# A change to a kernel

A Trainium2 kernel in raw Bass. Each change is traced through the code before it is run; then its result is given, and at the end why.

## The inputs

From the reference program:

~~~python
kernel_name = 'mk_conv_preact_d2_conv_nhwc64_2f6f09'
~~~

The reference program's inputs, by name, type and shape:

~~~text
x: float32 [1, 512, 512, 64]
L0_conv_sequence_mask: int32 [1, 512]
L0_conv_norm_w: float32 [64]
L0_conv_norm_b: float32 [64]
L0_conv_left_w: float32 [64, 64]
L0_conv_left_b: float32 [64]
L0_conv_right_w: float32 [64, 64]
L0_conv_right_b: float32 [64]
L0_conv_lgate_w: float32 [64, 64]
L0_conv_lgate_b: float32 [64]
L0_conv_rgate_w: float32 [64, 64]
L0_conv_rgate_b: float32 [64]
L0_conv_ogate_w: float32 [64, 64]
L0_conv_ogate_b: float32 [64]
L0_conv_onorm_w: float32 [64]
L0_conv_onorm_b: float32 [64]
L0_conv_out_w: float32 [64, 64]
L0_conv_out_b: float32 [64]
L1_conv_w_real: float32 [64, 64, 12, 12]
L1_conv_w_imag: float32 [64, 64, 12, 12]
~~~

## The kernel

This version passes the check below. Parts that the changes do not touch are left out, as marked.

~~~python
from contextlib import ExitStack
import numpy as np
import concourse.bass as bass
from concourse import mybir
F32 = mybir.dt.float32
F32R = mybir.dt.float32r
I32 = mybir.dt.int32
ALU = mybir.AluOpType
ACT = mybir.ActivationFunctionType
AX = mybir.AxisListType
P = 128
L = 512
C = 64
G = 32
CG = C // G
MODES = 12
M2 = 2 * MODES
TOK = L * L
TR = 8
NT = L // TR
UN = TR // 2
WT = L // P
# ... lines 23 to 30 stand in the diff
TG = 4
GW = RG * H
BG = 4
RING = 4
UB = 2 * BG
UNITS = L // 2
NBLK = UNITS // UB
LEAD = 16
def host_tables():
    pos = np.arange(L)[:, None] * np.arange(MODES)[None, :] * (2 * np.pi / L)
# ... lines 41 to 43 left out
    by_slot = fourier.reshape(P // RG, WS, M2)
    basis_rows = np.einsum("rs,ptm->rptsm", row, by_slot).reshape(P, WS, RG * M2).astype(np.float32)
# ... lines 46 to 48 left out
    inverse_columns = np.zeros((RG, P // RG, WS, RG, P // RG), np.float32)
    for r in range(RG):
        inverse_columns[r, :M2, :, r, :] = inverse.reshape(M2, P // RG, WS).transpose(0, 2, 1)
    pick = np.zeros((P, P), np.float32)
    pick[:4] = np.tile(np.kron(np.eye(2), np.ones((1, C))), (2, 1))
    half = np.arange(P) // C
    same = (half[:, None] == half[None, :]).astype(np.float32)
    centre = (np.eye(P) - same / C).astype(np.float32)
    group = np.arange(C) // CG
    pair = (group[:, None] == group[None, :]).astype(np.float32) / CG
    return {
# ... lines 60 to 64 left out
        "t_inverse_columns": inverse_columns.reshape(P, WS, P),
# ... lines 66 to 68 left out
class Tools:
    def __init__(self, nc, ctx, phase):
        self.nc, self.ctx, self.phase = nc, ctx, phase
    def sb(self, name, shape, dt=F32):
        return self.ctx.enter_context(self.nc.sbuf_tensor(f"{self.phase}_{name}", shape, dt))
    def ps(self, name, shape):
        n = int(np.prod(shape[1:]))
        banks = -(-n // 512)
        whole = self.ctx.enter_context(self.nc.psum_tensor(f"{self.phase}_{name}_ps", [shape[0], banks * 512], F32))
        view = whole[:, 0:n]
        if len(shape) == 2:
            return view
        names = "abcd"[:len(shape) - 1]
        return view.rearrange(f"p ({' '.join(names)}) -> p {' '.join(names)}", **dict(zip(names, shape[1:])))
    def sem(self, name):
        return self.ctx.enter_context(self.nc.semaphore(f"{self.phase}_{name}"))
def chained(eng, sem, start=0):
    n = [start]
    def link(instruction):
        n[0] += 1
        instruction.then_inc(sem, 1)
        eng.wait_ge(sem, n[0])
    return link
# ... lines 92 to 114 stand in the diff
        w_raw_bd = t.sb("w_raw_bd", [P, 5, P])
        w_full = t.sb("w_full", [P, 3, P])
        nw = t.sb("nw", [P, 1])
        nb = t.sb("nb", [P, 1])
        bias_in = t.sb("bias_in", [P, 5])
        centre = t.sb("centre", [P, P])
        onw = t.sb("onw", [P, 1])
        onb = t.sb("onb", [P, 1])
        out_b = t.sb("out_b", [P, 1])
        ow_bd = t.sb("ow_bd", [P, P])
# ... lines 125 to 133 left out
        rstd = t.sb("rstd", [P, G])
        scale = t.sb("scale", [P, G])
        shift = t.sb("shift", [P, G])
        root = t.sb("root", [P, G])
# ... lines 138 to 152 left out
        for i, n in enumerate(names):
            for h in range(2):
                loads.append((w_raw[h * C:(h + 1) * C, i, :], ins[f"L0_conv_{n}_w"]))
        for h in range(2):
            rows = slice(h * C, (h + 1) * C)
            def col(v):
                return v.rearrange("(c o) -> c o", o=1)
            loads.append((nw[rows, :], col(ins["L0_conv_norm_w"])))
            loads.append((nb[rows, :], col(ins["L0_conv_norm_b"])))
            loads.append((onw[rows, :], col(ins["L0_conv_onorm_w"])))
            loads.append((ow[rows, :], ins["L0_conv_out_w"]))
            loads.append((onb[rows, :], col(ins["L0_conv_onorm_b"])))
            loads.append((out_b[rows, :], col(ins["L0_conv_out_b"])))
            for i, n in enumerate(names):
                loads.append((bias_in[rows, i:i + 1], col(ins[f"L0_conv_{n}_b"])))
        loads.append((keep.basis_rows[:, :, :], tab["t_basis_rows"]))
        loads.append((pick[:, :], tab["t_pick"]))
        loads.append((mask_col[:, :], ins["L0_conv_sequence_mask"].rearrange("a (p t) -> (a p) t", t=WT)))
        loads.append((mask_row[:, :], ins["L0_conv_sequence_mask"]))
        loads.append((centre[:, :], tab["t_centre"]))
        loads.append((keep.ident[:, :], tab["t_ident"]))
        loads.append((keep.basis[:, :, :], tab["t_basis"]))
        loads.append((keep.pair[:, :], tab["t_pair"]))
# ... lines 176 to 187 stand in the diff
            pool.memset(ow_bd[:, :], 0.0).then_inc(pool_set, 1)
            pool.memset(keep.eps[:, :], EPS).then_inc(pool_set, 1)
            pool.memset(w_full[:, :, :], 0.0).then_inc(pool_set, 1)
            pool.memset(keep.w2_bd[:, :], 0.0).then_inc(pool_set, 1)
            pool.memset(ones_row[:, :], 1.0).then_inc(pool_set, 1)
            pool.memset(keep.ones[:, :], 1.0).then_inc(pool_set, 1)
            pool.memset(ones[:, :], 1.0 / P).then_inc(ones_set, 1)
        @block.scalar
        def _(act):
# ... lines 197 to 201 left out
        def _(pe):
            pe.wait_ge(loaded, DMA * len(loads))
            pe.wait_ge(scaled_ready, 1)
            pe.matmul(w_ps[:, :, :], centre[:, :], w_scaled[:, :, :], start=True, stop=True)
            pe.matmul(ow_ps[:, :], centre[:, :], ow_scaled[:, :], start=True, stop=True)
            pe.wait_ge(raw_ready, 1)
            for i in range(5):
                pe.matmul(b_ps[:, i:i + 1], w_raw_bd[:, i, :], nb[:, :], start=True, stop=True)
            pe.wait_ge(pool_set, 7)
            pe.matmul(c_ps[:, :], ow_bd[:, :], onb[:, :], start=True, stop=True)
            pe.wait_ge(row_ready, 1)
# ... lines 213 to 234 stand in the diff
            dve.tensor_scalar(w_scaled[:, :, :], w_raw[:, :, :], nw[:, 0:1], None, ALU.mult).then_inc(scaled_ready, 1)
            for h in range(2):
                rows = slice(h * C, (h + 1) * C)
                dve.tensor_copy(ow_bd[rows, h * C:(h + 1) * C], ow[rows, :])
                last = dve.tensor_copy(w_raw_bd[rows, :, h * C:(h + 1) * C], w_raw[rows, :, :])
            last.then_inc(raw_ready, 1)
            dve.tensor_copy(keep.pick[:, :], pick[:, :])
            dve.tensor_copy(maskf_row[:, :], mask_row[:, :]).then_inc(row_ready, 1)
            link(dve.tensor_copy(maskf_col[:, :], mask_col[:, :]))
            dve.tensor_tensor(keep.mask_sq[:, :], maskf_col[:, :], maskf_col[:, :], ALU.mult)
            dve.wait_ge(products, 1)
            for h in range(2):
                rows = slice(h * C, (h + 1) * C)
                dve.tensor_copy(w_full[rows, 2, h * C:(h + 1) * C], w_ps[rows, 4, :])
                dve.tensor_copy(keep.w2_bd[rows, h * C:(h + 1) * C], ow_ps[rows, :])
            for h in range(2):
                rows = slice(h * C, (h + 1) * C)
                dve.tensor_copy(w_full[:, 0, rows], w_ps[:, 2 * h, :])
                dve.tensor_copy(w_full[:, 1, rows], w_ps[:, 2 * h + 1, :])
                dve.tensor_tensor(keep.b_val[rows, :], b_ps[rows, 2 * h:2 * h + 1], bias_in[rows, 2 * h:2 * h + 1], ALU.add)
                dve.tensor_tensor(keep.b_gate[rows, :], b_ps[rows, 2 * h + 1:2 * h + 2],
                                  bias_in[rows, 2 * h + 1:2 * h + 2], ALU.add)
            dve.tensor_tensor(keep.b_out[:, :], b_ps[:, 4:5], bias_in[:, 4:5], ALU.add)
            dve.tensor_tensor(keep.c_col[:, :], c_ps[:, :], out_b[:, :], ALU.add)
            link(dve.tensor_copy(mask_wide[:, :], m_ps[:, :]))
            for i, (w_high, w_low) in enumerate((keep.w_val, keep.w_gate, keep.w_og)):
                link(dve.tensor_copy(w_high[:, :], w_full[:, i, :]))
                dve.tensor_tensor(w_low[:, :], w_full[:, i, :], w_high[:, :], ALU.subtract)
# ... lines 263 to 281 stand in the diff
            dve.tensor_copy(keep.gn_scale[:, :].rearrange("p (g e) -> p g e", e=CG),
                            scale[:, :].unsqueeze(2).to_broadcast([P, G, CG]))
            link(dve.scalar_tensor_tensor(out=shift[:, :], in0=mean0[:, :], scalar=-1.0, in1=scale[:, :],
                                          op0=ALU.mult, op1=ALU.mult))
            dve.tensor_copy(keep.gn_shift[:, :].rearrange("p (g e) -> p g e", e=CG),
                            shift[:, :].unsqueeze(2).to_broadcast([P, G, CG]))
# ... lines 288 to 294 stand in the diff
        low = [t.sb(f"low{k}", [P, L], F32R) for k in range(2)]
        sig = [t.sb(f"sig{k}", [P, 2 * L]) for k in range(2)]
        stats = [t.sb(f"stats{k}", [P, BG * WS // 2, 6]) for k in range(2)]
        half_var = [t.sb(f"half_var{k}", [P, BG * WS]) for k in range(2)]
        three_halves = t.sb("three_halves", [P, BG * WS])
        halved = t.sb("halved", [P, BG * WS], I32)
        guess = [t.sb(f"guess{k}", [P, BG * WS]) for k in range(2)]
        guess_sq = t.sb("guess_sq", [P, BG * WS])
        prod = t.sb("prod", [P, BG * WS])
        rest = t.sb("rest", [P, BG * WS])
# ... lines 305 to 309 left out
        x_loaded = [t.sem(f"x_loaded{k}") for k in range(RING)]
        lr_stored = [t.sem(f"lr_stored{k}") for k in range(RING)]
        g_stored = [t.sem(f"g_stored{k}") for k in range(RING)]
# ... lines 313 to 329 left out
        x_v = x.rearrange("a h w c -> (a h w c)").rearrange("(n g p f) -> n p g f", g=BG, p=P, f=WS * C)
        lr_v = lr_d.rearrange("s e (n r) j -> n s e (r j)", r=RG)
        g_v = gate_d.rearrange("e d (n r) j -> n (e d) (r j)", r=RG)
        block = ctx.enter_context(nc.Block())
        def units(eng, lead, slot):
            for u in range(-lead, 2 * UB * RING):
                slot(u, u % (UB * RING), 0)
            with eng.Fori(2, UNITS // (UB * RING) - 1) as j:
                for u in range(UB * RING):
                    slot(UB * RING * j + u, u, j)
            for u in range(UNITS - UB * RING, UNITS):
                slot(u, u % (UB * RING), UNITS // (UB * RING) - 1)
# ... lines 342 to 345 left out
        def at_least(eng, sem, value):
            if not (is_int(value) and value <= 0):
                eng.wait_ge(sem, value)
        def tile(m):
            m = m % (UB * RING)
            return xb[m // UB][:, m % UB // 2, WS // 2 * (m % 2):WS // 2 * (m % 2) + WS // 2, :]
        def tokens(m):
            m = m % UB
            return slice(WS // 2 * m, WS // 2 * m + WS // 2)
        def blocks_before(n, m, j, ahead):
            if is_int(n):
                return (n + ahead) // UB
            return RING * j + (m + ahead) // UB
        def rounds_before(n, m, j, ahead, size):
            if is_int(n):
                return (n + ahead) // size
            return (UB * RING // size) * j + (m + ahead) // size
        @block.sync
# ... lines 364 to 371 stand in the diff
                    group = rounds_before(n, m, j, 0, 2)
                    sp.wait_ge(gated, n + 1)
                    sp.dma_start(lr_v[group], lr[b][:, :, :]).then_inc(lr_stored[b], DMA)
                    sp.wait_ge(g_done, n + 1)
                    sp.dma_start(g_v[group], gout[b][:, :]).then_inc(g_stored[b], DMA)
                if m % UB == UB - 2:
                    k = blocks_before(n, m, j, 0) + RING
                    if not (is_int(k) and k >= NBLK):
                        sp.wait_ge(turned, n + 2)
                        load(k, m // UB)
            units(sp, 0, slot)
            for b in range(RING):
                sp.wait_ge(lr_stored[b], DMA * (L // RG // RING))
                sp.wait_ge(g_stored[b], DMA * (L // RG // RING))
        @block.gpsimd
        def _(pool):
            def shift(n, m):
                pool.wait_ge(scaled, n + 1)
                pool.tensor_tensor(tile(m), tile(m), keep.gn_shift[:, :].unsqueeze(1).to_broadcast([P, WS // 2, C]),
                                   ALU.add).then_inc(shifted, 1)
            def newton(k, b, step):
                done = 12 * k + 4 * step
                pool.wait_ge(small, 3 * k + 3)
                at_least(pool, root_step, done)
                pool.tensor_tensor(guess_sq[:, :], guess[b][:, :], guess[b][:, :], ALU.mult).then_inc(root_step, 1)
                pool.wait_ge(root_step, done + 1)
                pool.tensor_tensor(prod[:, :], guess_sq[:, :], half_var[b][:, :], ALU.mult).then_inc(root_step, 1)
                pool.wait_ge(root_step, done + 2)
                pool.tensor_tensor(rest[:, :], three_halves[:, :], prod[:, :], ALU.subtract).then_inc(root_step, 1)
                pool.wait_ge(root_step, done + 3)
                pool.tensor_tensor(guess[b][:, :], rest[:, :], guess[b][:, :], ALU.mult).then_inc(root_step, 1)
            def normalise(n, m, k):
                pool.wait_ge(root_step, 12 * k + 12)
                pool.wait_ge(measured, n + 1)
                root = guess[m // UB % 2][:, tokens(m)].unsqueeze(2).to_broadcast([P, WS // 2, C])
                pool.tensor_tensor(tile(m), tile(m), root, ALU.mult).then_inc(xn_ready, 1)
            def slot(n, m, j):
# ... lines 409 to 412 left out
                if (m + 5) % UB < 3:
                    if inside(n + 5):
                        newton(blocks_before(n, m, j, 5), (m + 5) // UB % 2, (m + 5) % UB)
# ... lines 416 to 419 left out
        def _(pe):
            def transposes(n, m):
                pe.wait_ge(xn_ready, n + 1)
                at_least(pe, low_ready, n - 1)
                for i in range(RG):
                    pair = tile(m)[:, 2 * i:2 * i + 2, :].rearrange("p t c -> p (t c)")
                    last = pe.transpose(x_ps[m % 2][:, i:L:RG], pair, keep.ident[:, :])
                last.then_inc(turned, 1)
            def product(bank, w, m, rows):
                w_high, w_low = w
                pe.matmul(bank, w_high[rows, :], high[m % 2][rows, :], start=True, stop=False)
                pe.matmul(bank, w_high[rows, :], low[m % 2][rows, :], start=False, stop=False)
                return pe.matmul(bank, w_low[rows, :], high[m % 2][rows, :], start=False, stop=True)
            def both(bank, w, m):
                w_high, w_low = w
                halves = [(bank[:, L * e:L * e + L], slice(C * e, C * e + C)) for e in range(2)]
                for out, rows in halves:
                    pe.matmul(out, w_high[rows, :], high[m % 2][rows, :], start=True, stop=False)
                for out, rows in halves:
                    pe.matmul(out, w_high[rows, :], low[m % 2][rows, :], start=False, stop=False)
                for out, rows in halves:
                    last = pe.matmul(out, w_low[rows, :], high[m % 2][rows, :], start=False, stop=True)
                return last
            def slot(n, m, j):
                if inside(n + 1):
                    transposes(n + 1, m + 1)
                if inside(n):
                    pe.wait_ge(high_ready, n + 1)
                    pe.wait_ge(low_ready, n + 1)
                    at_least(pe, sig_ready, n)
                    both(g_ps, keep.w_gate, m).then_inc(gates_in, 1)
                    at_least(pe, g_done, n)
                    product(o_ps[:, :], keep.w_og, m, slice(0, P)).then_inc(o_in, 1)
                    at_least(pe, gated, n)
# ... lines 454 to 456 left out
        def _(act):
            def copy_turned(n, m):
                act.wait_ge(turned, n + 1)
                at_least(act, vals_in, n - 1)
                act.activation(high[m % 2][:, :], x_ps[m % 2][:, :], ACT.Copy).then_inc(high_ready, 1)
            def sigmoid(n, m):
                act.wait_ge(gates_in, n + 1)
                at_least(act, gated, n - 1)
                act.activation(sig[m % 2][:, :], g_ps[:, :], ACT.Sigmoid, bias=keep.b_gate[:, 0:1]).then_inc(sig_ready, 1)
            def gate(n, m, j):
                act.wait_ge(o_in, n + 1)
                if m % 2 == 0:
                    at_least(act, g_stored[m // 2 % RING], DMA * rounds_before(n, m, j, 0, 2 * RING))
                out = gout[m // 2 % RING][:, :].rearrange("p (q u) -> p q u", u=2 * RG)
# ... lines 471 to 473 left out
                if inside(n + 1):
                    copy_turned(n + 1, m + 1)
                if inside(n):
                    sigmoid(n, m)
                    gate(n, m, j)
            units(act, 1, slot)
        @block.vector
        def _(dve):
            dve.tensor_copy(scale_ps[:, :], keep.gn_scale[:, :]).then_inc(scale_set, 1)
# ... lines 483 to 489 stand in the diff
                dve.wait_ge(shifted, n + 1)
                if m % UB == 0:
                    at_least(dve, small, 3 * k - 5)
                for i in range(RG):
                    last = dve.bn_stats(stats[m // UB % 2][:, RG * (m % UB) + i, :],
                                        tile(m)[:, 2 * i:2 * i + 2, :].rearrange("p t c -> p c t"))
                last.then_inc(measured, 1)
            def first_guess(n, k, b):
                dve.wait_ge(measured, n + 1)
                if not (is_int(k) and k < 2):
                    dve.wait_ge(xn_ready, UB * k - UB)
                spread = stats[b][:, :, 2:6:3]
                half = half_var[b][:, :].rearrange("p (t e) -> p t e", e=2)
                dve.tensor_scalar(half, spread, 0.5 / C, 0.5 * EPS, ALU.mult, ALU.add).then_inc(small, 1)
# ... lines 504 to 507 left out
                dve.tensor_scalar(guess[b][:, :].bitcast(I32), halved[:, :], -1, 0x5EF759DF, ALU.mult,
                                  ALU.add).then_inc(small, 1)
            def low_part(n, m):
                dve.wait_ge(high_ready, n + 1)
                at_least(dve, vals_in, n - 1)
                dve.tensor_tensor(low[m % 2][:, :], x_ps[m % 2][:, :], high[m % 2][:, :], ALU.subtract).then_inc(low_ready, 1)
            def value(n, m, j):
                dve.wait_ge(sig_ready, n + 1)
                dve.wait_ge(vals_in, n + 1)
                if m % 2 == 0:
                    at_least(dve, lr_stored[m // 2 % RING], DMA * rounds_before(n, m, j, 0, 2 * RING))
                out = lr[m // 2 % RING][:, :, :].rearrange("p e (q u) -> p (e q) u", u=2 * RG)
                dve.scalar_tensor_tensor(out=out[:, :, RG * (m % 2):RG * (m % 2) + RG],
# ... lines 521 to 523 left out
                                         op0=ALU.add, op1=ALU.mult).then_inc(gated, 1)
            def slot(n, m, j):
                if inside(n + 1):
                    low_part(n + 1, m + 1)
                if inside(n + 16):
                    scale(n + 16, m + 16, rounds_before(n, m, j, 16, UB * RING))
                if inside(n + 13):
                    measure(n + 13, m + 13, blocks_before(n, m, j, 13))
                    if (m + 13) % UB == UB - 1:
                        first_guess(n + 13, blocks_before(n, m, j, 13), (m + 13) // UB % 2)
# ... lines 534 to 536 left out
def contract(nc, lr_d, mixed_d, scale_d, keep):
    with ExitStack() as ctx:
        t = Tools(nc, ctx, "ct")
# ... lines 540 to 547 left out
        total = t.sb("total", [P, 2, WT, H])
# ... lines 549 to 569 left out
        side_v = lr_d.rearrange("(s d) e (p t) j -> s d p e (t j)", s=2, t=WT)
# ... lines 571 to 573 left out
        def channels(eng, body):
            for n in range(2):
                body(n, n, 0)
            with eng.Fori(1, C // 2 - 1) as j:
# ... lines 578 to 611 left out
        def _(pe):
            def body(n, b, j):
# ... lines 614 to 617 left out
                for i in range(WT):
# ... lines 619 to 621 left out
                    for k in range(WT):
# ... lines 623 to 626 left out
                        last = pe.matmul(bank, low, l_hi[b][:, :, k, :], start=False, stop=(k == WT - 1))
                    last.then_inc(summed, 1)
            channels(pe, body)
        @block.scalar
        def _(act):
            def high(n, b, j):
# ... lines 633 to 635 left out
                for k in range(WT):
                    last = act.activation(l_hi[b][:, :, k, :], lt[b][:, :, k, :], ACT.Copy, scale=keep.mask_sq[:, k:k + 1])
                last.then_inc(l_high, 1)
# ... lines 639 to 659 left out
        def _(pool):
            pool.memset(total[:, :, :, :], 0.0).then_inc(totals_set, 1)
            pool.memset(total_sq[:, :, :, :], 0.0).then_inc(totals_set, 1)
            pool.wait_ge(totals_set, 2)
            def body(n, b, j):
# ... lines 665 to 667 left out
                pool.tensor_tensor(total_sq[:, :, :, :], total_sq[:, :, :, :], om_sq[:, :, :, :],
                                   ALU.add).then_inc(total_sq_done, 1)
            channels(pool, body)
        @block.vector
        def _(dve):
            def low(n, b, j):
# ... lines 674 to 677 left out
                for k in range(WT):
                    last = dve.scalar_tensor_tensor(out=l_lo[b][:, :, k, :], in0=lt[b][:, :, k, :],
                                                    scalar=keep.mask_sq[:, k:k + 1], in1=l_hi[b][:, :, k, :],
                                                    op0=ALU.mult, op1=ALU.subtract)
                last.then_inc(l_low, 1)
                dve.wait_ge(r_loaded[b], DMA * j + DMA)
                dve.wait_ge(r_high, n + 1)
                dve.tensor_tensor(r_lo[b][:, :, :, :], rt[b][:, :, :, :], r_hi[b][:, :, :, :],
                                  ALU.subtract).then_inc(r_low, 1)
            low(0, 0, 0)
            dve.wait_ge(totals_set, 1)
            def body(n, b, j):
# ... lines 690 to 701 left out
                dve.tensor_tensor(total[:, :, :, :], total[:, :, :, :], om[b][:, :, :, :],
                                  ALU.add).then_inc(total_done, 1)
            channels(dve, body)
            link = chained(dve, step)
            dve.wait_ge(total_done, C)
            mean, var, mask, high, low = [v[:, :, :, :].rearrange("p e t j -> p (e t j)")
                                          for v in (total, total_sq, keep.mask_row, r_hi[0], r_lo[0])]
            link(dve.scalar_tensor_tensor(out=mean, in0=mean, scalar=1.0 / C ** 2, in1=mean, op0=ALU.mult, op1=ALU.mult))
            dve.wait_ge(total_sq_done, C)
            link(dve.scalar_tensor_tensor(out=var, in0=var, scalar=1.0 / C, in1=mean, op0=ALU.mult, op1=ALU.subtract))
            link(dve.scalar_tensor_tensor(out=var, in0=var, scalar=0.0, in1=mask, op0=ALU.max, op1=ALU.mult))
            dve.tensor_tensor(var, var, mask, ALU.mult).then_inc(root_in, 1)
            dve.wait_ge(root_ready, 1)
            link(dve.reciprocal(mean, var))
            link(dve.tensor_tensor(mean, mean, mask, ALU.mult))
# ... lines 717 to 719 left out
            dve.tensor_tensor(low, mean, high, ALU.subtract).then_inc(scale_split, 1)
def finish_layer0(nc, x, mixed_d, gate_d, scale_d, x1_d, fourier_d, keep):
    MR, XR = 4, 4
    HW = GW // 2
    HALVES = 2 * GROUPS
    TH = 2 * TG
    LOOP = TH * XR
    with ExitStack() as ctx:
        t = Tools(nc, ctx, "fi")
        xt = [t.sb(f"x{b}", [P, TG, WS, C]) for b in range(XR)]
# ... lines 730 to 736 left out
        square = t.sb("square", [P, WS, C])
        square_sum = t.sb("square_sum", [P, WS, C])
# ... lines 739 to 745 left out
        x_loaded = [t.sem(f"x_loaded{b}") for b in range(XR)]
# ... lines 747 to 767 left out
        x_v = x.rearrange("a h w c -> (a h w c)").rearrange("(n g p f) -> n p g f", g=TG, p=P, f=WS * C)
        x1_v = x1_d.rearrange("h w c -> (h w c)").rearrange("(n g p f) -> n p g f", g=TG, p=P, f=WS * C)
        m_v = mixed_d.rearrange("e d (n r) j -> n (e d) (r j)", r=2 * RG)
        g_v = gate_d.rearrange("e d (n r) j -> n (e d) (r j)", r=2 * RG)
# ... lines 772 to 774 left out
        def halves(eng, lead, slot):
            for u in range(-lead, LOOP):
                slot(u, u, 0)
            with eng.Fori(1, HALVES // LOOP - 1) as j:
# ... lines 779 to 786 left out
        def at_least(eng, sem, value):
            if not (is_int(value) and value <= 0):
                eng.wait_ge(sem, value)
        def part(m, j, ahead, size):
            return (LOOP // size) * j + (m + ahead) // size
        @block.sync
        def _(sp):
# ... lines 794 to 799 left out
            def load_x(k, b):
                sp.dma_start(xt[b][:, :, :, :].rearrange("p g t c -> p g (t c)"), x_v[k]).then_inc(x_loaded[b], DMA)
# ... lines 802 to 811 left out
            def slot(n, m, j):
                if m % 2 == 0 and ahead_of(n, 4, HALVES) and not (is_int(n) and n < 0):
                    c = part(m, j, 4, 2)
                    sp.wait_ge(s_rounded, c - 1)
                    load_scale(c, m // 2 % 2)
                if m % 4 == 3 and ahead_of(n, 4 * MR, HALVES):
                    c = part(m, j, 0, 4)
# ... lines 819 to 822 left out
                if m % TH == 4 and ahead_of(n, 2 * TH, HALVES):
                    k = part(m, j, 2 * TH, TH)
                    b = (m // TH + 2) % XR
                    if not (is_int(k) and k < XR):
                        sp.wait_ge(x1_stored[b], DMA * part(m, j, 2 * TH, LOOP))
# ... lines 828 to 830 left out
        def _(pe):
            def spread(n, m, j):
                if m % 2 == 0:
                    pe.wait_ge(s_rounded, part(m, j, 0, 2) + 1)
# ... lines 835 to 840 left out
            def turn(g, b):
                pe.wait_ge(y_gated, 2 * g + 2)
                at_least(pe, x1_ready, g)
                for u in range(2 * RG):
                    last = pe.transpose(z_ps[:, P * u:P * u + P], gated[b][:, u:GW:2 * RG], keep.ident[:, :])
                last.then_inc(z_ready, 1)
            def transform(k, b, piece):
                if piece == 0:
                    pe.wait_ge(x1_ready, TG * k + TG)
                    at_least(pe, f_copied, k)
                for s in (2 * piece, 2 * piece + 1):
                    last = pe.matmul(f_ps, keep.basis_rows[:, s, :], xt[b][:, :, s, :], start=(s == 0), stop=(s == WS - 1))
                if piece == TH - 1:
                    last.then_inc(f_ready, 1)
            def slot(n, m, j):
                if ahead_of(n, 1, HALVES):
                    project_out(n + 1, m + 1)
                if ahead_of(n, 3, HALVES):
                    spread(n + 3, m + 3, j)
                if m % 2 == 0 and ahead_of(n, -2, HALVES):
                    turn(part(m, j, -2, 2), (m // 2 - 1) % 2)
                if ahead_of(n, -TH - 2, HALVES):
                    transform(part(m, j, -TH - 2, TH), (m - TH - 2) // TH % XR, (m - 2) % TH)
            pe.wait_ge(s_cleared, 2)
            halves(pe, 3, slot)
            pe.wait_ge(sum_done, GROUPS)
            for h in range(2):
                last = pe.matmul(sum_ps, keep.ones[:, :], square_sum[:, 8 * h:8 * h + 8, :], start=(h == 0), stop=(h == 1))
            last.then_inc(ss_done, 1)
        @block.scalar
        def _(act):
# ... lines 872 to 876 left out
            def slot(n, m, j):
                if m % 2 == 0 and ahead_of(n, 4, HALVES) and not (is_int(n) and n < 0):
                    round_scale(part(m, j, 4, 2), m // 2 % 2, part(m, j, 4, 4))
                if m % 2 == 1 and ahead_of(n, -3, HALVES):
                    g = part(m, j, -3, 2)
                    act.wait_ge(x1_ready, g + 1)
                    at_least(act, sum_done, g)
                    at = (m - 3) // 2
                    act.activation(square[:, :, :], xt[at // TG % XR][:, at % TG, :, :], ACT.Square).then_inc(squared, 1)
                if m % TH == 2 and ahead_of(n, -2 * TH - 2, HALVES):
                    k = part(m, j, -2 * TH - 2, TH)
# ... lines 888 to 890 left out
                    at_least(act, f_stored[b], RG * DMA * part(m, j, -2 * TH - 2, 2 * TH))
# ... lines 892 to 905 left out
            for b in range(2):
                act.wait_ge(f_stored[b], RG * DMA * (GROUPS // TG // 2))
        @block.gpsimd
        def _(pool):
# ... lines 910 to 912 left out
            def slot(n, m, j):
                if m % 2 == 1 and ahead_of(n, -3, HALVES):
                    g = part(m, j, -3, 2)
                    pool.wait_ge(squared, g + 1)
                    at_least(pool, sum_done, g)
                    pool.tensor_tensor(square_sum[:, :, :], square_sum[:, :, :], square[:, :, :], ALU.add).then_inc(sum_done, 1)
            halves(pool, 0, slot)
        @block.vector
        def _(dve):
            def scale(n, m, j):
                if m % 4 == 0:
                    dve.wait_ge(m_loaded[m // 4 % MR], DMA * part(m, j, 0, 4 * MR) + DMA)
                dve.wait_ge(s_ready, n + 1)
                at_least(dve, y_ready, n - 1)
                dve.tensor_tensor(scaled[m % 2][:, :], mt[m // 4 % MR][:, m % 4, :], s_ps[m % 2], ALU.mult).then_inc(m_scaled, 1)
            def gate(n, m, j):
                if m % 4 == 0:
                    dve.wait_ge(g_loaded[m // 4 % MR], DMA * part(m, j, 0, 4 * MR) + DMA)
                dve.wait_ge(y_ready, n + 1)
                if m % 2 == 0:
                    at_least(dve, z_ready, part(m, j, -2, 2))
                dve.scalar_tensor_tensor(out=gated[m // 2 % 2][:, HW * (m % 2):HW * (m % 2) + HW], in0=y_ps[m % 2],
                                         scalar=keep.c_col[:, 0:1], in1=gt[m // 4 % MR][:, m % 4, :],
                                         op0=ALU.add, op1=ALU.mult).then_inc(y_gated, 1)
            def add_x(g, at, j):
                if at % TG == 0:
                    dve.wait_ge(x_loaded[at // TG % XR], DMA * part(2 * at, j, 0, LOOP) + DMA)
                dve.wait_ge(z_ready, g + 1)
                here = xt[at // TG % XR][:, at % TG, :, :].rearrange("p t c -> p (t c)")
                dve.tensor_tensor(here, z_ps, here, ALU.add).then_inc(x1_ready, 1)
            def slot(n, m, j):
# ... lines 944 to 947 left out
                if m % 2 == 1 and ahead_of(n, -3, HALVES):
                    add_x(part(m, j, -3, 2), (m - 3) // 2, j)
            halves(dve, 2, slot)
            link = chained(dve, step)
            dve.wait_ge(ss_done, 1)
            link(dve.tensor_reduce(row_sum[:, :], sum_ps.rearrange("m (r c) -> m c r", c=C), AX.X, ALU.add))
            link(dve.tensor_tensor(row_sum[:, :], row_sum[:, :], keep.ident[0:C, 0:C], ALU.mult))
            link(dve.tensor_reduce(keep.sum_sq[:, :], row_sum[:, :], AX.X, ALU.add))
def layer1(nc, fourier_d, x1_d, w_real, w_imag, inverse_rows, inverse_columns, out, keep):
    NM = MODES
    NG = 4
    GR = L // NG
    GP = P // NG
    NTG = GROUPS // TG
    XR = 5
    CB = L // GR
    with ExitStack() as ctx:
        t = Tools(nc, ctx, "la")
        early = t.sb("early", [P, M2 * WT * C + C * MODES * MODES])
        rows = early[:, 0:M2 * WT * C].rearrange("p (m r c) -> p m r c", r=WT, c=C)
# ... lines 968 to 981 left out
        inv_cols = t.sb("inv_cols", [P, WS, P])
        col = t.sb("col", [P, GR, C])
        span = TG * WS * C
# ... lines 985 to 1013 left out
        x_v = x1_d.rearrange("h w c -> (h w c)").rearrange("(n g p f) -> n p g f", g=TG, p=P, f=WS * C)
        o_v = out.rearrange("a h w c -> (a h w c)").rearrange("(n g p f) -> n p g f", g=TG, p=P, f=WS * C)
# ... lines 1016 to 1018 left out
        def fill_spectrum(copy, a):
            for g in range(NG):
                at = GP * g + 8 * a
                last = copy(spectrum[GP * g:GP * g + M2, :, at:at + 8], q_ps[a].rearrange("m n o -> m o n"))
            return last
# ... lines 1024 to 1026 left out
        def _(sp):
# ... lines 1028 to 1032 left out
            for n in range(2):
                sp.dma_start(by_group(xt[n]), x_v[n]).then_inc(loaded[n], DMA)
            sp.wait_ge(z_ready, 1)
            for n in range(2, XR):
                sp.dma_start(by_group(xt[n]), x_v[n]).then_inc(loaded[n], DMA)
            for n in range(NTG):
                b = n % XR
                sp.wait_ge(y_done, WS // 2 * n + WS // 2)
                sp.dma_start(o_v[n], by_group(xt[b])).then_inc(stored[b], DMA)
                if 1 <= n <= NTG - XR:
                    b = (n - 1) % XR
                    sp.wait_ge(stored[b], DMA * ((n - 1) // XR + 1))
                    sp.dma_start(by_group(xt[b]), x_v[n - 1 + XR]).then_inc(loaded[b], DMA)
# ... lines 1046 to 1051 left out
        def _(pe):
            pe.wait_ge(f_loaded, DMA)
            for n in range(M2):
                for k in range(WT):
                    last = pe.matmul(f_ps[n // NM][:, M2 * (n % NM):M2 * (n % NM) + M2],
                                     rows[:, n, k, :],
                                     keep.basis[:, k, :], start=(k == 0), stop=(k == WT - 1))
            last.then_inc(f_ready, 1)
# ... lines 1060 to 1064 left out
            for n in range(NM):
                for m in range(NM):
                    last = pe.matmul(z_ps[:, n * NM + m, :], w[:, :, m, n], xm[:, n * NM + m, :],
                                     start=True, stop=True)
            last.then_inc(z_ready, 1)
            pe.wait_ge(q_in, 1)
            for n in range(M2):
                last = pe.transpose(q_ps[n // 8][:, n % 8, :], q[:, n, :], keep.ident[0:C, 0:C])
            last.then_inc(q_ready, 1)
# ... lines 1074 to 1076 left out
            for i in range(C // CB):
                if i >= 4:
                    pe.wait_ge(col_dve if i % 2 == 0 else col_act, (i - 4) // 2 + 1)
                for o in range(CB):
                    last = pe.matmul(ps[i % 4][:, GR * o:GR * o + GR], spectrum[:, CB * i + o, :], inv_rows[:, :],
                                     start=True, stop=True)
                last.then_inc(col_ready, 1)
            pe.wait_ge(col_dve, C // CB // 2)
            pe.wait_ge(col_act, C // CB // 2)
            for n in range(NTG):
                for s in range(WS):
                    if s % 2 == 0 and WS // 2 * n + s // 2 >= 8:
                        pe.wait_ge(y_done, WS // 2 * n + s // 2 - 7)
                    bank = ps[s // 2].rearrange("p (g t c) -> p g t c", g=TG, c=C)
                    last = pe.matmul(bank[:, :, s % 2, :], inv_cols[:, s, :], col[:, TG * n:TG * n + TG, :],
                                     start=True, stop=True)
                    if s % 2 == 1:
                        last.then_inc(y_ready, 1)
# ... lines 1095 to 1107 left out
        def _(dve):
            link = chained(dve, step)
            dve.wait_ge(f_ready, 1)
            for a in range(2):
                last = dve.tensor_copy(four[:, NM * a:NM * a + NM, :].rearrange("p n m -> p (n m)"), f_ps[a])
            link(last)
            dve.tensor_tensor(xr[:, :, :], four[:, 0:NM, 0:NM], four[:, NM:M2, NM:M2], ALU.subtract)
            dve.tensor_tensor(xi[:, :, :], four[:, 0:NM, NM:M2], four[:, NM:M2, 0:NM], ALU.add)
            dve.tensor_scalar(mean_in[:, :], four[:, 0, 0:1], 1.0 / TOK, None, ALU.mult)
            dve.tensor_scalar(sq_in[:, :], keep.sum_sq[:, :], 1.0 / TOK, None, ALU.mult).then_inc(sums_in, 1)
            dve.wait_ge(sums_ready, 1)
            link(dve.tensor_copy(sums[:, :], s_ps[:, 0:2]))
            link(dve.tensor_tensor(v[:, 0:1], sums[:, 0:1], sums[:, 0:1], ALU.mult))
            link(dve.tensor_tensor(v[:, 1:2], sums[:, 1:2], v[:, 0:1], ALU.subtract))
            dve.tensor_scalar(v[:, 5:6], v[:, 1:2], 0.0, EPS, ALU.max, ALU.add).then_inc(root_in, 1)
            link(dve.tensor_scalar(v[:, 2:3], sums[:, 0:1], float(TOK), None, ALU.mult))
            dve.wait_ge(root_ready, 1)
            link(dve.reciprocal(v[:, 3:4], root[:, :]))
            link(dve.tensor_tensor(xr[:, 0, 0:1], xr[:, 0, 0:1], v[:, 2:3], ALU.subtract))
            link(dve.tensor_scalar(v[:, 4:5], v[:, 3:4], -1.0, None, ALU.mult))
            xr_f = xr[:, :, :].rearrange("p n m -> p (n m)")
            xi_f = xi[:, :, :].rearrange("p n m -> p (n m)")
            dve.tensor_scalar(xm[0:C, :, 0], xr_f, v[:, 3:4], None, ALU.mult)
            dve.tensor_scalar(xm[0:C, :, 1], xi_f, v[:, 4:5], None, ALU.mult)
            dve.tensor_scalar(xm[C:P, :, 0], xi_f, v[:, 3:4], None, ALU.mult)
            dve.tensor_scalar(xm[C:P, :, 1], xr_f, v[:, 3:4], None, ALU.mult).then_inc(x_ready, 1)
            dve.wait_ge(z_ready, 1)
            link(dve.tensor_copy(z[:, :, :], z_ps[:, :, :]))
# ... lines 1136 to 1138 left out
            dve.tensor_scalar(q[:, 0:NM, NM:M2], zi, -1.0, None, ALU.mult)
            dve.tensor_scalar(q[:, NM:M2, 0:NM], zi, -1.0, None, ALU.mult)
            dve.tensor_scalar(q[:, NM:M2, NM:M2], zr, -1.0, None, ALU.mult).then_inc(q_in, 1)
# ... lines 1142 to 1148 left out
            for n in range(NTG):
                dve.wait_ge(loaded[n % XR], DMA * (n // XR) + DMA)
                for s in range(WS // 2):
                    dve.wait_ge(y_ready, WS // 2 * n + s + 1)
                    two = by_group(xt[n % XR])[:, :, 2 * C * s:2 * C * s + 2 * C]
                    dve.tensor_tensor(two, ps[s].rearrange("p (g f) -> p g f", g=TG), two, ALU.add).then_inc(y_done, 1)
class Keep:
    pass
def program(nc, ins, tab, out):
    x = ins["x"]
    lr_d = nc.dram_tensor("lr_d", [2 * C, 2, L, H], F32, kind="Internal").ap()
    mixed_d = nc.dram_tensor("mixed_d", [2, C, L, H], F32, kind="Internal").ap()
    gate_d = nc.dram_tensor("gate_d", [2, C, L, H], F32, kind="Internal").ap()
    x1_d = nc.dram_tensor("x1_d", [L, L, C], F32, kind="Internal").ap()
    fourier_d = nc.dram_tensor("fourier_d", [GROUPS, M2, RG, C], F32, kind="Internal").ap()
    scale_d = nc.dram_tensor("scale_d", [2, 2, L, H], F32, kind="Internal").ap()
    with ExitStack() as ctx:
        t = Tools(nc, ctx, "keep")
# ... lines 1167 to 1171 left out
        with ExitStack() as layer0:
            t = Tools(nc, layer0, "layer0")
            k.gn_scale = t.sb("gn_scale", [P, C])
            k.gn_shift = t.sb("gn_shift", [P, C])
            k.w_val = [t.sb(f"w_val_{part}", [P, P], F32R) for part in ("high", "low")]
            k.w_gate = [t.sb(f"w_gate_{part}", [P, P], F32R) for part in ("high", "low")]
            k.w_og = [t.sb(f"w_og_{part}", [P, P], F32R) for part in ("high", "low")]
            k.b_val = t.sb("b_val", [P, 1])
            k.b_gate = t.sb("b_gate", [P, 1])
            k.b_out = t.sb("b_out", [P, 1])
            k.w2_bd = t.sb("w2_bd", [P, P])
            k.c_col = t.sb("c_col", [P, 1])
            k.eps = t.sb("eps", [P, 1])
            k.pick = t.sb("pick", [P, P], F32R)
            k.basis_rows = t.sb("basis_rows", [P, WS, RG * M2])
# ... lines 1187 to 1194 stand in the diff
               tab["t_inverse_columns"], out, k)
def kernel(**inputs):
    import concourse.bacc as bacc
    from concourse.bass_utils import run_bass_kernel_spmd
    nc = bacc.Bacc("TRN2", target_bir_lowering=False, num_devices=1)
    arrays, ins, tab = {}, {}, {}
    for name, value in inputs.items():
        a = np.ascontiguousarray(value)
        arrays[f"in_{name}"] = a
        ins[name] = nc.dram_tensor(f"in_{name}", a.shape, mybir.dt.from_np(a.dtype), kind="ExternalInput").ap()
    for name, a in host_tables().items():
        a = np.ascontiguousarray(a)
        arrays[name] = a
        tab[name] = nc.dram_tensor(name, a.shape, mybir.dt.from_np(a.dtype), kind="ExternalInput").ap()
    out = nc.dram_tensor("out_0", (1, L, L, C), F32, kind="ExternalOutput").ap()
    program(nc, ins, tab, out)
    r = run_bass_kernel_spmd(nc, [arrays], core_ids=[0])
    return r.results[0]["out_0"]
~~~

## The check

Each version is built for the chip and then run in the instruction-level simulator with its race detector on. The run must end, and the outputs must be finite and agree with the reference within bounds. A version can fail by a data race, a semaphore race, a deadlock, NaN or inf, wrong values, a read of memory that it has not written, or a refusal by the build. The simulator fills memory that was never written with NaN and refuses most reads of bytes that still belong to an earlier tile. The race detector takes semaphore waits and drains, with what follows from them, as order. Queue order serves between TensorE's matmuls and transposes, except in the row-tile case below; on another engine it does not order a compute instruction's write after an earlier compute instruction's read, whatever the distance. It also counts as data races, when nothing orders them, two engines on one PSUM bank and 32-partition quadrant, reads included; two matmuls from different row tiles of one tiling mode into one bank and quadrant; and two Pool instructions in which different Q7 cores both read or both write the same 16 partitions, the cores being counted from each operand's start partition. A wait on an engine's compute instruction covers its earlier compute instructions. Most reads of SBUF or PSUM bytes last written under another tensor's name are refused, padding included.

## Change 1, to the kernel above

~~~diff
--- before.py
+++ after.py
@@ -23,8 +23,11 @@
 H = L // 2
 EPS = 1e-5
 DMA = 16
-STATS_T = 128
+STATS_T = 256
 NCHUNK = TOK // (P * STATS_T)
+STATS_ORDER = list(range(1, NCHUNK)) + [0]
+SPLIT = 4
+SLOTS = SPLIT + NCHUNK - 2
 RG = 4
 WS = L * RG // P
 GROUPS = L // RG
@@ -92,23 +95,26 @@
 def prepare(nc, x, ins, tab, keep):
     with ExitStack() as ctx:
         t = Tools(nc, ctx, "pr")
-        xc = [t.sb(f"x{b}", [P, STATS_T, C]) for b in range(2)]
-        stats = t.sb("stats", [P, G, NCHUNK, 6])
-        part = t.sb("part", [P, G, 2])
+        spare = t.sb("spare", [P, STATS_T, C])
+        xc = [spare[:, :, :], keep.ring[:, :, :, :, :].rearrange("p k g t c -> p (k g t) c")]
+        stats = t.sb("stats", [P, G, 6 * SLOTS])
+        dev = t.sb("dev", [P, G, 2 * SLOTS])
+        dev_sq = t.sb("dev_sq", [P, G, 2 * SLOTS])
+        halves_sum = t.sb("halves_sum", [P, G])
+        wholes_sum = t.sb("wholes_sum", [P, G])
+        inner_sum = t.sb("inner_sum", [P, G])
+        total = t.sb("total", [P, G])
         mean0 = t.sb("mean0", [P, G])
         var0 = t.sb("var0", [P, G])
-        dev = t.sb("dev", [P, G])
-        sq = t.sb("sq", [P, G])
-        spread = t.sb("spread", [P, G])
         ones = t.sb("ones", [P, P])
         mean_ps = t.ps("mean", [P, 256])
-        x_loaded = [t.sem(f"x_loaded{b}") for b in range(2)]
+        x_loaded = [[t.sem(f"x_loaded{b}{h}") for h in range(2)] for b in range(2)]
         ones_set = t.sem("ones_set")
         chunk_done = t.sem("chunk_done")
         mean_ready = t.sem("mean_ready")
         var_ready = t.sem("var_ready")
         spread_ready = t.sem("spread_ready")
-        x_v = x.rearrange("a h w c -> (a h w c)").rearrange("(n p t c) -> n p t c", p=P, t=STATS_T, c=C)
+        x_v = x.rearrange("a h w c -> (a h w c)").rearrange("(n g p f) -> n p g f", n=NCHUNK, p=P, f=WS * C)
         names = ["left", "lgate", "right", "rgate", "ogate"]
         w_raw = t.sb("w_raw", [P, 5, C])
         w_scaled = t.sb("w_scaled", [P, 5, C])
@@ -176,12 +182,14 @@
         block = ctx.enter_context(nc.Block())
         @block.sync
         def _(sp):
-            for b in range(2):
-                sp.dma_start(xc[b][:, :, :], x_v[b]).then_inc(x_loaded[b], DMA)
-            with sp.Fori(1, NCHUNK // 2) as j:
-                for b in range(2):
-                    sp.wait_ge(chunk_done, 2 * j + b - 1)
-                    sp.dma_start(xc[b][:, :, :], x_v[2 * j + b]).then_inc(x_loaded[b], DMA)
+            for i, n in enumerate(STATS_ORDER):
+                if i >= 2:
+                    sp.wait_ge(chunk_done, i - 1)
+                for h in range(2):
+                    half = xc[i % 2][:, STATS_T // 2 * h:STATS_T // 2 * h + STATS_T // 2, :]
+                    rows = GROUPS // NCHUNK // 2
+                    sp.dma_start(half.rearrange("p (g t) c -> p g (t c)", t=WS),
+                                 x_v[n][:, rows * h:rows * h + rows, :]).then_inc(x_loaded[i % 2][h], DMA)
         @block.gpsimd
         def _(pool):
             pool.memset(w_raw_bd[:, :, :], 0.0).then_inc(pool_set, 1)
@@ -213,22 +221,30 @@
             pe.matmul(m_ps[:, :], ones_row[:, :], maskf_row[:, :], start=True, stop=True).then_inc(products, 1)
             pe.wait_ge(ones_set, 1)
             pe.wait_ge(spread_ready, 1)
-            pe.matmul(mean_ps[:, 0:G], ones[:, :], dev[:, :], start=True, stop=True).then_inc(mean_ready, 1)
+            pe.matmul(mean_ps[:, 0:G], ones[:, :], total[:, :], start=True, stop=True).then_inc(mean_ready, 1)
             pe.wait_ge(spread_ready, 2)
-            pe.matmul(mean_ps[:, G:2 * G], ones[:, :], spread[:, :], start=True, stop=True).then_inc(var_ready, 1)
+            pe.matmul(mean_ps[:, G:2 * G], ones[:, :], total[:, :], start=True, stop=True).then_inc(var_ready, 1)
         @block.vector
         def _(dve):
             link = chained(dve, step)
-            def statistics(n, b, j):
-                dve.wait_ge(x_loaded[b], DMA * j + DMA)
-                for g in range(G):
-                    last = dve.bn_stats(stats[:, g, n, :], xc[b][:, :, CG * g:CG * g + CG])
+            def statistics(i):
+                b, done = i % 2, DMA * (i // 2) + DMA
+                if i in (0, NCHUNK - 1):
+                    for h in range(2):
+                        dve.wait_ge(x_loaded[b][h], done)
+                        at = 6 * (h if i == 0 else 2 + h)
+                        tok = slice(STATS_T // 2 * h, STATS_T // 2 * h + STATS_T // 2)
+                        for g in range(G):
+                            last = dve.bn_stats(stats[:, g, at:at + 6], xc[b][:, tok, CG * g:CG * g + CG])
+                else:
+                    for h in range(2):
+                        dve.wait_ge(x_loaded[b][h], done)
+                    at = 6 * (SPLIT + i - 1)
+                    for g in range(G):
+                        last = dve.bn_stats(stats[:, g, at:at + 6], xc[b][:, :, CG * g:CG * g + CG])
                 last.then_inc(chunk_done, 1)
-            def chunks(first, end):
-                with dve.Fori(first, end) as j:
-                    for b in range(2):
-                        statistics(2 * j + b, b, j)
-            chunks(0, NCHUNK // 4)
+            for i in range(2):
+                statistics(i)
             dve.wait_ge(loaded, DMA * len(loads))
             dve.wait_ge(pool_set, 7)
             dve.tensor_scalar(ow_scaled[:, :], ow[:, :], onw[:, 0:1], None, ALU.mult)
@@ -263,19 +279,27 @@
             by_parity = mask_wide[:, :].rearrange("p (j e) -> p e j", e=2)
             for k in range(WT):
                 dve.tensor_scalar(keep.mask_row[:, :, k, :], by_parity, maskf_col[:, k:k + 1], None, ALU.mult)
-            chunks(NCHUNK // 4, NCHUNK // 2)
+            for i in range(2, NCHUNK):
+                statistics(i)
             dve.wait_ge(chunk_done, NCHUNK)
-            for g in range(G):
-                last = dve.bn_aggr(part[:, g, :], stats[:, g, :, :].rearrange("p n s -> p (n s)"))
-            link(last)
-            dve.tensor_copy(dev[:, :], part[:, :, 0]).then_inc(spread_ready, 1)
+            means = stats[:, :, 1:6 * SLOTS:3]
+            inner = stats[:, :, 2:6 * SLOTS:3]
+            def weighted_sum(values):
+                dve.tensor_reduce(halves_sum[:, :], values[:, :, 0:2 * SPLIT], AX.X, ALU.add)
+                link(dve.tensor_reduce(wholes_sum[:, :], values[:, :, 2 * SPLIT:2 * SLOTS], AX.X, ALU.add))
+                return dve.scalar_tensor_tensor(out=total[:, :], in0=wholes_sum[:, :], scalar=2.0, in1=halves_sum[:, :],
+                                                op0=ALU.mult, op1=ALU.add)
+            weighted_sum(means).then_inc(spread_ready, 1)
+            dve.tensor_reduce(inner_sum[:, :], inner, AX.X, ALU.add)
             dve.wait_ge(mean_ready, 1)
-            link(dve.tensor_copy(mean0[:, :], mean_ps[:, 0:G]))
-            link(dve.tensor_tensor(sq[:, :], part[:, :, 0], mean0[:, :], ALU.subtract))
-            link(dve.tensor_tensor(spread[:, :], sq[:, :], sq[:, :], ALU.mult))
-            dve.tensor_tensor(spread[:, :], spread[:, :], part[:, :, 1], ALU.add).then_inc(spread_ready, 1)
+            link(dve.tensor_scalar(mean0[:, :], mean_ps[:, 0:G], 1.0 / (2 * STATS_T * NCHUNK // P), None, ALU.mult))
+            link(dve.tensor_tensor(dev[:, :, :], means, mean0[:, :].unsqueeze(2).to_broadcast([P, G, 2 * SLOTS]), ALU.subtract))
+            link(dve.tensor_tensor(dev_sq[:, :, :], dev[:, :, :], dev[:, :, :], ALU.mult))
+            link(weighted_sum(dev_sq[:, :, :]))
+            dve.scalar_tensor_tensor(out=total[:, :], in0=total[:, :], scalar=float(P), in1=inner_sum[:, :],
+                                     op0=ALU.mult, op1=ALU.add).then_inc(spread_ready, 1)
             dve.wait_ge(var_ready, 1)
-            link(dve.tensor_copy(var0[:, :], mean_ps[:, G:2 * G]))
+            link(dve.tensor_scalar(var0[:, :], mean_ps[:, G:2 * G], 1.0 / (CG * STATS_T * NCHUNK), None, ALU.mult))
             dve.tensor_scalar(rstd[:, :], var0[:, :], EPS, None, ALU.add).then_inc(root_in, 1)
             dve.wait_ge(root_ready, 1)
             link(dve.reciprocal(scale[:, :], root[:, :]))
@@ -288,7 +312,7 @@
 def project(nc, x, lr_d, gate_d, keep):
     with ExitStack() as ctx:
         t = Tools(nc, ctx, "pj")
-        xb = [t.sb(f"x{k}", [P, BG, WS, C]) for k in range(RING)]
+        xb = [keep.ring[:, k, :, :, :] for k in range(RING)]
         lr = [t.sb(f"lr{k}", [P, 2, RG * H]) for k in range(RING)]
         gout = [t.sb(f"gout{k}", [P, RG * H]) for k in range(RING)]
         high = [t.sb(f"high{k}", [P, L], F32R) for k in range(2)]
@@ -364,8 +388,6 @@
         def _(sp):
             def load(k, b):
                 sp.dma_start(xb[b][:, :, :, :].rearrange("p g t c -> p g (t c)"), x_v[k]).then_inc(x_loaded[b], DMA)
-            for k in range(RING):
-                load(k, k)
             def slot(n, m, j):
                 if m % 2 == 1:
                     b = m // 2 % RING
@@ -483,7 +505,7 @@
             dve.wait_ge(scale_set, 1)
             def scale(n, m, k):
                 if m % UB == 0:
-                    dve.wait_ge(x_loaded[m // UB % RING], DMA * k + DMA)
+                    at_least(dve, x_loaded[m // UB % RING], DMA * k)
                 dve.tensor_tensor(tile(m), tile(m), scale_ps[:, :].unsqueeze(1).to_broadcast([P, WS // 2, C]),
                                   ALU.mult).then_inc(scaled, 1)
             def measure(n, m, k):
@@ -1187,8 +1209,10 @@
             k.ones = t.sb("ones", [P, C])
             k.mask_sq = t.sb("mask_sq", [P, WT])
             k.mask_row = t.sb("mask_row", [P, 2, WT, H])
-            prepare(nc, x, ins, tab, k)
-            project(nc, x, lr_d, gate_d, k)
+            with ExitStack() as front:
+                k.ring = Tools(nc, front, "front").sb("ring", [P, RING, BG, WS, C])
+                prepare(nc, x, ins, tab, k)
+                project(nc, x, lr_d, gate_d, k)
             contract(nc, lr_d, mixed_d, scale_d, k)
             finish_layer0(nc, x, mixed_d, gate_d, scale_d, x1_d, fourier_d, k)
         layer1(nc, fourier_d, x1_d, ins["L1_conv_w_real"], ins["L1_conv_w_imag"], tab["t_inverse_rows"],
~~~

### Trace

1. The diff, hunk by hunk.
   - Constants: STATS_T is 256 and NCHUNK 8. STATS_ORDER is 1..7 then 0, SPLIT 4, SLOTS 10.
   - `prepare` buffers: `spare` [P,256,64] and a view of `keep.ring`. `stats` is repacked, `dev` is reshaped, `dev_sq`, `total` and three sums are new, and there are four `x_loaded` semaphores. `x_v` gets the group layout.
   - SP block: eight chunks, two half DMAs each.
   - PE: both statistics matmuls read `total`.
   - DVE: `statistics(i)` is unrolled and `bn_aggr` is replaced by weighted sums.
   - `project`: `xb` is a view of the ring, the four initial loads are gone, and the `scale` wait drops by one DMA.
   - `program`: an outer stack holds the ring for both phases.

2. Shapes of the chunk loads. x has 16777216 elements. With n=8, p=128 and f=16*64=1024, g is 16. `rows` is 128//8//2 = 8, so the source half is [128, 8, 1024]. The destination half is 128 tokens, split as (g=8, t=16), giving [128, 8, 1024]. These match. The ring is [P,4,4,16,64], and "(k g t)" is 256, contiguous, so `xc[1]` matches `spare`.

3. Is the data left in the ring what `project` expects? i=7 carries n=0 and 7%2=1, so it lands in `xc[1]`, the ring. Chunk 0 holds groups 0..15 at token index g*16+t. Ring slot k therefore holds groups 4k..4k+3, and `project`'s block k with BG=4 is the same groups in the same "p g f" order. Layout agrees for k=0..3.

4. Buffer reuse in `prepare`. i=0 and i=1 go without a wait. i=2 waits `chunk_done` >= 1, set by the last bn_stats of chunk 0, which covers the earlier ones. i=7 waits 6, so chunk 5, the ring's previous user, is finished. Each `x_loaded[b][h]` gets one DMA per visit, and the next is issued only after DVE passed the previous wait. DVE waits 16*(i//2)+16: 16 for i=0 and 1, 32 for i=3, 64 for i=7. Only a single DMA per semaphore is in flight, so no partial counts mix.

5. Could this hang? DVE does chunks 0 and 1, then waits `loaded`. SP issues i=2 after chunk 0 and i=3 after chunk 1, then blocks on `chunk_done` >= 3. The printed SP block carries none of the parameter loads, so `loaded` does not depend on SP getting further. The loop then runs 2..7 with no cycle.

6. Slots in `stats`. i=0 writes offsets 0 and 6, i=7 writes 12 and 18. i=1..6 write 6*(4+i-1) = 24..54. All ten slots (60 floats) are written exactly once, before any read. `wait_ge(chunk_done, NCHUNK)` with 8 increments precedes the reductions.

7. Does a whole-chunk bn_stats exceed a limit? It reads 256*2 = 512 elements per partition, against 256 before. The Trainium skill does not give a bn_stats free-size limit. Nothing printed contradicts 512, though it remains a residual uncertainty for the build.

8. The fields. `project` takes `stats[..., 2:6:3]` and multiplies by 0.5/C for half the variance over 64 values, so fields 2 and 5 are count times variance, and 1 and 4 are means. `1:60:3` and `2:60:3` give 20 entries each. The first 8 are half-chunk entries (count 128), the other 12 are whole-chunk entries (count 256).

9. Mean arithmetic. total = halves + 2*wholes, with weights 8 + 24 = 32. `ones` is 1/P, so the matmul averages over partitions. The divisor 2*256*8//128 is 32. Correct.

10. Variance arithmetic. The squared deviation sum per partition is inner + 128*(halves + 2*wholes), and `float(P)` is 128, equal to the half-chunk count. The final divisor CG*256*8 = 4096 equals 2048 tokens times 2 channels. Correct.

11. Order in the weighted sums. `halves_sum` has no link, but the linked `wholes_sum` follows it, and that wait covers both before `scalar_tensor_tensor`. Is the rewrite of `halves_sum`, `wholes_sum` and `total` safe against the earlier reads? The first combine increments `spread_ready`, PE waits it and increments `mean_ready` after reading `total`, and DVE waits that before going on. Both the DVE reads and the PE read are closed. `inner_sum` is issued before several links and is covered by them. The last combine reads `total` after `link(weighted_sum(...))`.

12. PSUM bank of `mean_ps`. DVE's read of columns 0:G is linked before `spread_ready` reaches 2, and PE's second matmul waits for 2. DVE then waits `var_ready`. PE and DVE never meet in the bank. Operands are fp32, only one PSUM input per instruction, all legal for DVE.

13. `project` without initial loads. Blocks 0..3 have k=0 ((n+16)//32), so `at_least` emits no wait. Who orders DVE's read after the DMA? DVE itself waited for both `x_loaded[1][h]` at 64. The in-place write after the bn_stats reads of the same bytes is ordered by DVE's own `chunk_done` >= 8. Pool, PE and ACT touch tiles only through `scaled`, `shifted`, `xn_ready` and what follows.

14. Later rounds. SP at m=6 of the first block loads k=0+4 into slot 0 after `turned` >= n+2, the first increment of `x_loaded[0]`. Scaling block 4 is unit 32, k=1, and waits 16. A middle trip, j=3, m=0: k = 3, wait 48; slot 0 has by then had loads of blocks 4, 8 and 12. The last round is 7: wait 112, and slot b has seven loads (4+b .. 28+b). Fori ends at j=6, where the largest k is 24+3+4 = 31, inside NBLK. Counts balance.

15. Names and lifetime. `front_ring` is written and read under a single tensor. Its stack outlives both phases and closes before `contract`. `prepare` now holds 64 + 64 KiB plus 7.5 KiB of stats, 5 KiB of `dev` buffers and a few tens of KiB of weights, masks and tables, well under 208 KiB by the printed shapes. `project` holds the same 64 KiB as before. The removed `part`, `sq` and `spread` have no printed reader left.

16. Weighing. No fault was found. The riskiest new access is DVE's first `scale` of ring tiles filled in the previous phase with no wait in `project`; DVE's own waits on `x_loaded[1][h]` and `chunk_done` close it. The 512-element bn_stats is the remaining doubt. The forecast is that the version passes.

Verdict before the run: it passes the check (chance of passing: 88 in 100).

### Result

The version passed the check. It also gave the right result on a Trainium2 chip.

## Why change 1 passed

A near version failed with a semaphore race:

~~~text
SemaphoreRace: DVE (I-152) waits for semaphore $100 pr_x_loaded0 >= 16, which can be met by SP (I-52) (incremented it to 16) and also by SP (I-53) (incremented it to 32): on hardware the wait may pass after either.
~~~

From that version to this one:

~~~diff
--- before.py
+++ after.py
@@ -109,5 +109,5 @@
         ones = t.sb("ones", [P, P])
         mean_ps = t.ps("mean", [P, 256])
-        x_loaded = [t.sem(f"x_loaded{b}") for b in range(2)]
+        x_loaded = [[t.sem(f"x_loaded{b}{h}") for h in range(2)] for b in range(2)]
         ones_set = t.sem("ones_set")
         chunk_done = t.sem("chunk_done")
@@ -190,5 +190,5 @@
                     rows = GROUPS // NCHUNK // 2
                     sp.dma_start(half.rearrange("p (g t) c -> p g (t c)", t=WS),
-                                 x_v[n][:, rows * h:rows * h + rows, :]).then_inc(x_loaded[i % 2], DMA)
+                                 x_v[n][:, rows * h:rows * h + rows, :]).then_inc(x_loaded[i % 2][h], DMA)
         @block.gpsimd
         def _(pool):
@@ -229,8 +229,8 @@
             link = chained(dve, step)
             def statistics(i):
-                b, done = i % 2, 2 * DMA * (i // 2)
+                b, done = i % 2, DMA * (i // 2) + DMA
                 if i in (0, NCHUNK - 1):
                     for h in range(2):
-                        dve.wait_ge(x_loaded[b], done + DMA * h + DMA)
+                        dve.wait_ge(x_loaded[b][h], done)
                         at = 6 * (h if i == 0 else 2 + h)
                         tok = slice(STATS_T // 2 * h, STATS_T // 2 * h + STATS_T // 2)
@@ -238,5 +238,6 @@
                             last = dve.bn_stats(stats[:, g, at:at + 6], xc[b][:, tok, CG * g:CG * g + CG])
                 else:
-                    dve.wait_ge(x_loaded[b], done + 2 * DMA)
+                    for h in range(2):
+                        dve.wait_ge(x_loaded[b][h], done)
                     at = 6 * (SPLIT + i - 1)
                     for g in range(G):
~~~

The easiest place to break is the first visit, i=0, which loads `x_v[1]`. SP issues its two half loads back to back, and DVE starts on the first half while the second may still be in flight. The line that keeps this right is `x_loaded = [[t.sem(f"x_loaded{b}{h}") for h in range(2)] for b in range(2)]`, together with `.then_inc(x_loaded[i % 2][h], DMA)` and `dve.wait_ge(x_loaded[b][h], done)`. Each semaphore then has one DMA in flight, because a buffer is reloaded only after `sp.wait_ge(chunk_done, i - 1)`. A value of 16 can only mean that this half has landed.

The near version put both halves on `x_loaded[i % 2]` and waited `done + DMA * h + DMA`, which is 16 for the first half. The message names that wait (I-152) and two SP increments, I-52 and I-53, likely the two half loads of i=0.

The rule comes from the message, and the Trainium skill's DMA page agrees: the 16 increments of a DMA arrive per engine, so two DMAs in flight can together reach 16 before the first has landed. Stale data on a chip from the near version is not run.

The handover to `project` holds too. The initial `load(k, k)` and the first-round wait are gone, but DVE had already waited for both halves of the last chunk at 64 and then for `chunk_done` 8.

The trace in hindsight. The forecast was right. Step 4 decided it: one DMA in flight per `x_loaded[b][h]`, with waits of 16, 16, 32 and 64 for i = 0, 1, 3 and 7, which recount correctly. Step 13 closed the other real risk, ring tiles used without a wait in `project`.

One example in step 14 is misplaced, without effect on the verdict: in the loop trip j=3, m=0 the `scale` call is for unit 112, which is block 14 in slot 2, loaded by blocks 6, 10 and 14. The wait of 48 is right, and blocks 4, 8 and 12 belong to unit 96 in slot 0, which is scaled at j=2, m=16. Steps 4 and 5 also use "chunk 0" for the chunk visited at i=0, which is `x_v[1]`. 

The result settles the doubt of step 7: `bn_stats` over 256 tokens of 2 channels, 512 elements, builds and gives right values, on the chip as well. It also bears out the field reading of step 8. Step 15 rested partly on an estimate, since some allocations are left out. Step 5 relied on the parameter loads being issued outside the printed SP block.

To carry over. When one load is split into several DMAs so that compute can start on the first part, check that no two DMAs in flight share a semaphore on which an intermediate value is waited for. When a later phase drops its own loads and waits, find the wait that already covers those bytes.
